# A change to a kernel

A Trainium2 kernel in raw Bass. Each change is traced through the code before it is run; then its result is given, and at the end why.

## The inputs

From the reference program:

~~~python
kernel_name = 'mk_perceiver_d1_seqx_r8_f3d151'
~~~

The reference program's inputs, by name, type and shape:

~~~text
x: float32 [32, 32, 256]
ctx_512: float32 [32, 257, 64]
L0_xattn_Wq: float32 [2048, 256]
L0_xattn_w_kc_q: float32 [16, 128, 192]
L0_xattn_w_kc_kv: float32 [16, 128, 64]
L0_xattn_W_qr: float32 [16, 192, 64]
L0_xattn_W_kr: float32 [16, 64, 64]
L0_xattn_Wo: float32 [256, 2048]
L0_attn_wq_codes: float32 [256, 2048]
L0_attn_wq_scales: float32 [8, 2048]
L0_attn_bq: float32 [2048]
L0_attn_wk_codes: float32 [256, 2048]
L0_attn_wk_scales: float32 [8, 2048]
L0_attn_bk: float32 [2048]
L0_attn_wv_codes: float32 [256, 2048]
L0_attn_wv_scales: float32 [8, 2048]
L0_attn_bv: float32 [2048]
L0_attn_wo_codes: float32 [2048, 256]
L0_attn_wo_scales: float32 [64, 256]
L0_attn_bo: float32 [256]
L0_ffn_router_weight: float32 [64, 256]
L0_ffn_gate_up_proj: float32 [64, 256, 192]
L0_ffn_down_proj: float32 [64, 96, 256]
~~~

## The kernel

This version passes the check below. Parts that the changes do not touch are left out, as marked.

~~~python
import concourse.bass as bass
from concourse import mybir
from contextlib import ExitStack
B, S, D = 32, 32, 256
NL, DC, DQ, R = 257, 64, 192, 64
H, HD = 16, 128
F = H * HD
E, I, TOPK, CAP = 64, 96, 8, 128
P = 128
T = B * S // P
BT = P // S
DCH = D // P
HP = H // 2
ROWS = BT * H * S // P
RB = ROWS // BT
QC = DQ // 2
GH = 4
GROUPS = H // GH
# ... lines 19 to 24 left out
XS = ["kt1", "kt2", "cT0", "kt3", "cT1", "hT", "kt0", "qa", "qb", "cT2", "cT3", "out"]
XSPLIT = ["kt1", "kt2", "kt3", "kt0", "qa", "qb"]
XNEXT = ("hT", "kt0", "qa", "qb")
# ... lines 28 to 44 left out
FOLD_PARTS = (0, 0, 2, 3)
PART0 = [sum(FOLD_PARTS[:g]) for g in range(GROUPS + 1)]
TILE_PARTS = dict(zip((0, 2, 3, 5, 6, 8, 9, 11, 12, 14, 15), range(PART0[GROUPS], PARTS)))
NPB = 6
BUFFER = [u % 3 for u in range(PART0[GROUPS])]
BUFFER += [(PART0[GROUPS] % 3 + n) % NPB for n in range(PARTS - PART0[GROUPS])]
# ... lines 51 to 56 left out
FREE = 1
def build(nc, x, ctx_in, Wq, kcq, kckv, Wqr, Wkr, Wo_x, codes, scales, bq, bk, bv, bo, rw, gup, dnp,
# ... lines 59 to 62 left out
    with ctx:
        def sb(name, shape, dt=f32):
            return ctx.enter_context(nc.sbuf_tensor(name, shape, dt))
        def sem(name):
            return ctx.enter_context(nc.semaphore(name))
        bank = [ctx.enter_context(nc.psum_tensor(f"bank{n}", [P, 512], f32)) for n in range(8)]
# ... lines 69 to 71 left out
        before = sb("before", [P, P], bf16)
# ... lines 73 to 79 left out
        X = sb("X", [P, T, D])
        M = sb("M", [P, DCH, H * DC])
        N = sb("N", [P, HP, D])
# ... lines 83 to 89 left out
        rwT = sb("rwT", [P, DCH, E])
        cosT = sb("cosT", [P, 3, DC])
        sinT = sb("sinT", [P, 3, DC])
        C = sb("C", [P, BT, 3, DC])
        Ct = sb("Ct", [P, BT, 3, DC])
        Cr = sb("Cr", [P, BT, 3, 2, DC])
# ... lines 96 to 98 left out
        h1T = sb("h1T", [P, DCH, P])
        qspace = sb("qspace", [P, BT * HP * S])
        q2 = [qspace[:, n * (BT * HP * S // 2):(n + 1) * (BT * HP * S // 2)].bitcast(f16).rearrange("p (b c s) -> p b c s", b=BT, c=HP)
# ... lines 102 to 107 left out
        On = sb("On", [P, 2, RB, DC])
# ... lines 109 to 119 left out
        def cut(n, parts=P):
            a = at[0]
            at[0] += n
            assert at[0] <= SPACE
            return space[0:parts, a:a + n]
        fWq = [cut(GH * D).rearrange("p (h d) -> p h d", h=GH) for _ in range(2)]
        fkq = [cut(GH * DQ).rearrange("p (h d) -> p h d", h=GH) for _ in range(2)]
        fqr = [cut(GH * 2 * R, QC).rearrange("p (h c d) -> p h c d", h=GH, c=2) for _ in range(2)]
        fkr = [cut(GH * R, DC).rearrange("p (h d) -> p h d", h=GH) for _ in range(2)]
        fkv = [cut(GH * DC).rearrange("p (h d) -> p h d", h=GH) for _ in range(2)]
        fWo = [cut(DCH * GH * HD).rearrange("p (c h d) -> p c h d", c=DCH, h=GH) for _ in range(2)]
        fqrT = cut(GH * 2 * QC, R).rearrange("p (h c d) -> p h c d", h=GH, c=2)
        fkrT = cut(GH * DC, R).rearrange("p (h d) -> p h d", h=GH)
        fWoT = cut(GH * D).rearrange("p (h d) -> p h d", h=GH)
        fkqT = qspace[0:QC, :].rearrange("p (h c d) -> p h c d", h=GH, c=2)
        cflat = cT[:, :, :].rearrange("p a b -> p (a b)")
        fG = cflat[0:QC, 0:GH * 2 * DC].rearrange("p (h c d) -> p h c d", h=GH, c=2)
        fQ = cflat[:, 512:512 + GH * DC].rearrange("p (h d) -> p h d", h=GH)
        at[0] = 0
        qS = cut(H * P).rearrange("p (h t) -> p h t", h=H)
        kS = cut(H * P).rearrange("p (h t) -> p h t", h=H)
        V = cut(F)
        oTh, oTl = (cut(H * P // 2).bitcast(f16).rearrange("p (h t) -> p h t", h=H) for _ in range(2))
        h2h, h2l = (cut(DCH * P // 2).bitcast(f16).rearrange("p (c t) -> p c t", c=DCH) for _ in range(2))
        h3T = cut(DCH * P).rearrange("p (c t) -> p c t", c=DCH)
        sS = cut(H * S).rearrange("p (h t) -> p h t", h=H)
        sT = cut(H * S).rearrange("p (h t) -> p h t", h=H)
        oh = cut(TOPK * E).rearrange("p (k e) -> p k e", k=TOPK)
        oh2 = cut(TOPK * E).rearrange("p (k e) -> p k e", k=TOPK)
# ... lines 149 to 173 left out
        ring = sb("ring", [P, NB * (DCH * 2 * I + D)])
        gu0 = ring[:, 0:NB * DCH * 2 * I].rearrange("p (n c f) -> p n c f", n=NB, c=DCH)
        dn0 = ring[0:I, NB * DCH * 2 * I:].rearrange("p (n d) -> p n d", n=NB)
        NW1 = NW - NB
        Wlf = Wl[:, :, :].rearrange("p u f -> p (u f)").bitcast(f32)
        gu1 = Wlf[:, 0:NW1 * DCH * 2 * I].rearrange("p (n c f) -> p n c f", n=NW1, c=DCH)
        dn1 = Wlf[0:I, NW1 * DCH * 2 * I:NW1 * (DCH * 2 * I + D)].rearrange("p (n d) -> p n d", n=NW1)
# ... lines 181 to 186 left out
        xeT = Wf[:, 0:768].rearrange("p (n c t) -> p n c t", n=NT, c=DCH)
# ... lines 188 to 193 left out
        TBANK = (bank[0], bank[1], bank[6])
        GBANK = (bank[2], bank[3], bank[7])
        etok = sb("etok", [P, NYE], u32)
        ysum = [space[:, n * TOPK * D:(n + 1) * TOPK * D] for n in range(5)]
        ysum += [M[:, :, :].rearrange("p a b -> p (a b)"), N[:, :, :].rearrange("p a b -> p (a b)"),
# ... lines 199 to 204 left out
        rest_in = [sem("fold_rest_in0"), sem("fold_rest_in1")]
# ... lines 206 to 214 left out
        f_a, f_b, f_ta, f_td, f_g, f_gd, f_n, f_na, f_q, f_qd, f_m, f_md = (sem(n) for n in (
# ... lines 216 to 218 left out
        xd = [sem("x_drained0"), sem("x_drained1")]
        x_high = sem("x_high")
# ... lines 221 to 228 left out
        e_t, e_tc, e_gu, e_silu, e_h, e_dn, e_ye = (sem(n) for n in (
            "e_transposed", "e_xT_ready", "e_gate_up", "e_silu", "e_hidden", "e_down", "e_out_ready"))
        e_pick, y_link, y_ready = sem("e_picked"), sem("y_link"), sem("y_ready")
        passed = sem("passed")
        def alone(e):
            e.sem_inc(passed, 1)
# ... lines 235 to 240 stand in the diff
        def spos(name, j, more=1):
            name = name[:2] if name[:2] == "wo" else name
            n = SS.index(name)
            if name in BEFORE:
                j = j + 1
            return n % 2, j * (len(SS) // 2) + n // 2 + more
        LAST_BANK = {**{f"{w}{n}": n for w in "qk" for n in range(4)}, **{f"pv{n}": n for n in range(4)},
                     "v0": 4, "v1": 5, "v2": 4, "v3": 5, "wo": 4}
        LAST_USER = {"k0": "q0", "k1": "q1", "k3": "q3", "v3": "v1", "log": "hT"}
        LAST_FREE = ("q0", "q1", "q2", "q3", "v0", "v1", "pv0", "pv1", "pv2", "pv3")
        def sbank(name, j):
            name = name[:2] if name[:2] == "wo" else name
            if isinstance(j, int) and j == T - 1 and name in LAST_BANK:
                return bank[LAST_BANK[name]]
            return SBANK[SS.index(name) % 2]
        def high_count(name, i):
            return (i if name in XNEXT else i + 1) * len(XSPLIT) + XSPLIT.index(name) + 1
        def wait_pos(e, sems, pos):
            e.wait_ge(sems[pos[0]], pos[1] + (FREE if sems in (xd, sd) else 0))
        def part_of(w, u):
            return w[:, u // 2, 1024 * (u % 2):1024 * (u % 2) + 1024]
        def q_halves(name, parity, half, src):
            a = 4 * (name == "qb")
            dst = q2[parity][DC * half:DC * half + DC, :, a:a + 4, :].rearrange("p b c s -> p c b s")
            return dst, src[DC * parity:DC * parity + DC, :].rearrange("p (c b s) -> p c b s", c=4, b=BT)
        @block.sync
        def _(e):
            def load_fold_first(g):
                half = g % 2
                hs = slice(g * GH, g * GH + GH)
                fs = slice(g * GH * HD, (g + 1) * GH * HD)
                if g >= 2:
                    e.wait_ge(f_a, g - 1)
                for c in range(2):
                    e.dma_start(fqr[half][:, :, c], Wqr[hs, c * QC:(c + 1) * QC, :].rearrange("h q r -> q h r")).then_inc(rope_in[half], 16)
                e.dma_start(fkr[half], Wkr[hs].rearrange("h d r -> d h r")).then_inc(rope_in[half], 16)
                if g >= 2:
                    e.wait_ge(f_b, g - 1)
                e.dma_start(fkq[half], kcq[hs].rearrange("h k q -> k h q")).then_inc(fold_in[half], 16)
                for c in range(DCH):
                    e.dma_start(fWo[half][:, c], Wo_x[c * P:(c + 1) * P, fs].rearrange("p (h k) -> p h k", h=GH)).then_inc(fold_in[half], 16)
            def load_fold_rest(g):
                half = g % 2
                hs = slice(g * GH, g * GH + GH)
                fs = slice(g * GH * HD, (g + 1) * GH * HD)
                if g >= 2:
                    e.wait_ge(f_m, g - 1)
                e.dma_start(fkv[half], kckv[hs].rearrange("h k d -> k h d")).then_inc(rest_in[half], 16)
                e.dma_start(fWq[half], Wq[fs, :].rearrange("(h k) d -> k h d", h=GH)).then_inc(rest_in[half], 16)
            def load_part(u):
# ... lines 291 to 293 left out
                elif n >= 3:
                    e.wait_ge(f_m, GROUPS)
# ... lines 296 to 310 left out
            def load_context(i):
# ... lines 312 to 314 left out
                e.dma_start(C[:, :, 2, :], ctx_in[bs, 2 * P, :].unsqueeze(0).to_broadcast([P, BT, DC])).then_inc(ctx_ld, 16)
# ... lines 316 to 362 left out
            e.wait_ge(h3_free, T + FREE)
# ... lines 364 to 380 left out
        def _(e):
# ... lines 382 to 401 left out
            def rope_products(i):
# ... lines 403 to 408 left out
                e.tensor_tensor(Ct[:, :, :, half:DC], C[:, :, :, 0:half],
                                sinT[:, :, half:DC].unsqueeze(1).to_broadcast([P, BT, 3, half]), ALU.mult).then_inc(rope_link, 1)
                e.wait_ge(rope_link, i * 3 + 2)
                e.tensor_tensor(C[:, :, :, :], C[:, :, :, :],
                                cosT[:, :, :].unsqueeze(1).to_broadcast([P, BT, 3, DC]), ALU.mult).then_inc(rope_link, 1)
            def rope_sums(i, b):
                e.wait_ge(rope_link, i * 3 + 3)
                if not isinstance(i, int) or i > 0:
# ... lines 417 to 420 left out
            def last_rows(i, b):
# ... lines 422 to 424 left out
                e.tensor_tensor(On[:, b % 2], Cr[:, b, 2, 0, :].unsqueeze(1).to_broadcast([P, RB, DC]),
                                pr[:, RB * (b % 2):RB * (b % 2) + RB, NL - 1:NL].to_broadcast([P, RB, DC]),
# ... lines 427 to 433 left out
            def scattered(j):
                e.wait_ge(scat, j * (16 * TOPK) + 16 * TOPK)
                e.sem_inc(h3_free, 1)
# ... lines 437 to 442 left out
            for u in range(PART0[GROUPS]):
# ... lines 444 to 485 left out
        def _(e):
            e.dma_start(rwr, rw).then_inc(rw_in, 16)
            for n, bias in enumerate((bq, bk, bv)):
                e.dma_start(brows[H * n:H * n + H, :], bias.rearrange("(h p) -> h p", p=P)).then_inc(bias_in, 16)
            e.dma_start(obias[:, :], bo.unsqueeze(0).to_broadcast([P, D])).then_inc(obias_in, 16)
            e.dma_start(cosT[:, :, :], rope_cos).then_inc(tab_in, 16)
            e.dma_start(sinT[:, :, :], rope_sin).then_inc(tab_in, 16)
# ... lines 493 to 511 stand in the diff
                elif name in ("qa", "qb"):
                    for n in range(2):
                        dst, s = q_halves(name, n, n, src)
                        ins = e.copy(dst, s)
                    ins.then_inc(x_high, 1)
                    return
                elif name[:2] == "kt":
                    e.copy(KTh[:, int(name[2]) % 2, 0:NL], src[:, 0:NL]).then_inc(x_high, 1)
                    return
                else:
                    b = int(name[2])
                    dst, s = cT[:, :, S * b:S * b + S], src[:, 0:D].rearrange("p (c t) -> p c t", c=HP)
                e.copy(dst, s).then_inc(xd[bk_], 1)
            def exp_row(i, r):
                e.wait_ge(maxed, i * ROWS + r + 1)
                if r % RB == 0:
# ... lines 528 to 530 left out
                    elif not isinstance(i, int) or i > 0:
                        e.wait_ge(on_ready, i * BT + (b - 1))
                s = r % (2 * RB)
                e.activation(pr[:, s, :], bank[r % 2][:, 0:NL], ACT.Exp, bias=nmax[:, s:s + 1],
                             accum_out=rsum[:, s:s + 1]).then_inc(expd, 1)
            def copy_row(i, r):
# ... lines 537 to 539 left out
                e.copy(pT[:, r % 2], bank[2][:, 0:2 * P].rearrange("p (c t) -> p c t", c=2)).then_inc(pt_ready, 1)
            def s_use(name, j):
                bk_, need = spos(name, j)
                src = sbank(name, j)
                if name == "rT":
                    e.wait_ge(sf[bk_], need)
                    e.copy(h3T, src[:, 0:D].rearrange("p (c t) -> p c t", c=DCH)).then_inc(sd[bk_], 1)
                elif name == "hT":
                    e.wait_ge(sf[bk_], need)
                    e.copy(h2h, src[:, 0:D].rearrange("p (c t) -> p c t", c=DCH)).then_inc(s_high, 1)
                elif name[0] == "v":
                    e.wait_ge(sf[bk_], need)
                    e.mul(V[:, 512 * int(name[1]):512 * int(name[1]) + 512], src[:, :], 1.0 / WS).then_inc(sd[bk_], 1)
                elif name[:2] == "pv":
                    e.wait_ge(sf[bk_], need)
                    g = int(name[2])
                    e.copy(oTh[:, 4 * g:4 * g + 4, :], src[:, :].rearrange("p (h t) -> p h t", h=4)).then_inc(s_high, 1)
# ... lines 557 to 562 left out
            def spread(j, q):
                e.wait_ge(sT_ready, j + 1)
                qs = slice(32 * q, 32 * q + 32)
                e.copy(diag[qs, :, qs], sT[qs]).then_inc(diag_ready, 1)
            def tile(i, j, m, last=False):
# ... lines 568 to 572 left out
                for r in range(STEPS):
                    if i is not None:
# ... lines 575 to 578 left out
                        for name in X_AT.get(r, ()):
                            if name in XNEXT and not last:
                                x_use(name, i + 1)
                            elif name not in XNEXT and name != "out":
                                x_use(name, i)
                        if isinstance(i, int) and i == 0 and r in TILE_PARTS:
                            part_high(TILE_PARTS[r])
                    if r == 13:
                        uses(ACT_BEHIND[r])
                    if j is not None and r in SPREAD_AT and (i is not None or SPREAD_AT[r] < 2):
# ... lines 589 to 597 stand in the diff
            for j in range(1, T - 2):
                tile(j + 1, j, j - 1)
            tile(T - 1, T - 2, T - 3, last=True)
            tile(None, T - 1, T - 2)
            tile(None, None, T - 1)
            def expert_copy(ex):
                e.wait_ge(e_t, ex + 1)
                e.copy(xeT[:, ex % NT], TBANK[ex % NT][:, 0:D].rearrange("p (c t) -> p c t", c=DCH)).then_inc(e_tc, 1)
# ... lines 606 to 613 left out
        def _(e):
            e.memset(count[:, :], 0.0).then_inc(zeroed, 1)
            e.wait_ge(rw_t, 1)
            e.tensor_copy(rwT[:, :, :], bank[7][:, 0:DCH * E].rearrange("p (c n) -> p c n", c=DCH)).then_inc(rwT_ready, 1)
            e.tensor_copy(bqk[:, :, :], bank[7][:, P:P + 2 * H].rearrange("p (n h) -> p n h", n=2)).then_inc(rwT_ready, 1)
            e.tensor_copy(bvT[:, :], bank[7][:, P + 2 * H:P + 3 * H]).then_inc(rwT_ready, 1)
# ... lines 620 to 641 left out
            def all_stats(half):
                if half == 0:
                    e.wait_ge(x_in, 16)
                    for t in range(T):
                        e.bn_stats(st0[:, t, :], X[:, t, :]).then_inc(n_link, 1)
                    e.wait_ge(n_link, T)
                    for t in range(T):
                        e.bn_aggr(mv0[:, t, :], st0[:, t, :]).then_inc(n_link, 1)
                else:
                    e.wait_ge(n_link, 2 * T)
                    done["n"] = 2 * T
                    var, y, t = mv0[:, :, 1], rs0[:, 0, :], rs0[:, 1, :]
                    root_guess(var, y, t, "n", 0)
                    for _ in range(NEWTON):
                        link(e.tensor_tensor(t, y, y, ALU.mult), "n", 0)
                        link(e.scalar_tensor_tensor(t, t, -0.5, var, ALU.mult, ALU.mult), "n", 0)
                        link(e.scalar_tensor_tensor(y, t, 1.5, y, ALU.add, ALU.mult), "n", 0)
            def part_mul(u):
                e.wait_ge(w_in[BUFFER[u]], 80 * BUFFER[:u + 1].count(BUFFER[u]))
                e.scalar_tensor_tensor(parts[BUFFER[u]][:, 0], parts[BUFFER[u]][:, 0], WS, parts[BUFFER[u]][:, 1], ALU.mult, ALU.mult).then_inc(w_mul, 1)
            def rope_copies(g):
                e.wait_ge(f_a, g + 1)
# ... lines 664 to 688 stand in the diff
                link(e.bn_stats(st[:, :], src), which, base)
                alone(e)
                link(e.bn_aggr(mv[:, :], st[:, :]), which, base)
            def norm_root(which, base, mv, rs):
                root_guess(mv[:, 1:2], rs[:, 0:1], rs[:, 1:2], which, base)
                root_steps(mv[:, 1:2], rs[:, 0:1], rs[:, 1:2], which, base, (0,))
            def norm_apply(dst, t, which, base, mv, rs, ready):
                src = X[:, bass.ds(t, 1), :].rearrange("p o d -> p (o d)")
                root_steps(mv[:, 1:2], rs[:, 0:1], rs[:, 1:2], which, base, range(1, NEWTON))
# ... lines 698 to 704 stand in the diff
                    ins = e.tensor_tensor(KTl[:, b, 0:NL], src[:, 0:NL], KTh[:, b, 0:NL], ALU.subtract)
                else:
                    for n in range(2):
                        high, s = q_halves(name, n, n, src)
                        ins = e.tensor_tensor(q_halves(name, n, 1 - n, src)[0], s, high, ALU.subtract)
                ins.then_inc(xd[bk_], 1)
            def max_row(i, r):
                e.wait_ge(scored, i * ROWS + r + 1)
                s = r % (2 * RB)
                e.tensor_reduce(nmax[:, s:s + 1], bank[r % 2][:, 0:NL], AX.X, ALU.max, negate=True).then_inc(maxed, 1)
            def normalise(i, b):
                e.wait_ge(summed, i * ROWS + RB * (b + 1))
                e.wait_ge(last_ready, i * BT + b + 1)
                link(e.tensor_tensor(On[:, b % 2], bank[3][:, 0:RB * DC].rearrange("p (r d) -> p r d", r=RB),
# ... lines 719 to 721 left out
                e.tensor_tensor(On[:, b % 2], On[:, b % 2], rinv[:, s:s + RB].unsqueeze(2).to_broadcast([P, RB, DC]),
                                ALU.mult).then_inc(on_ready, 1)
            def x_out(i):
                bk_, need = xpos("out", i)
                e.wait_ge(xf[bk_], need)
                src = X[:, bass.ds(i, 1), :].rearrange("p o d -> p (o d)")
                e.tensor_tensor(src, src, XBANK[bk_][:, 0:D], ALU.add).then_inc(xd[bk_], 1)
                e.wait_ge(xd[bk_], need + FREE)
# ... lines 730 to 737 left out
            def s_use(name, j):
                bk_, need = spos(name, j)
                src = sbank(name, j)
                if name[0] in "qk":
                    e.wait_ge(sf[bk_], need)
                    g, w = int(name[1]), int(name[0] == "k")
                    e.scalar_tensor_tensor((qS, kS)[w][:, 4 * g:4 * g + 4, :], src[:, :].rearrange("p (h t) -> p h t", h=4), 1.0 / WS,
                                           bqk[:, w, 4 * g:4 * g + 4].unsqueeze(2).to_broadcast([P, 4, P]), ALU.mult, ALU.add).then_inc(sd[bk_], 1)
                elif name == "sc":
                    e.wait_ge(sf[bk_], need)
                    s3 = src[:, :].rearrange("p (h t) -> p h t", h=H)
                    link(e.tensor_reduce(smax[:, :], s3, AX.X, ALU.max), "s", j)
                    e.tensor_tensor(sS, s3, smax[:, :].unsqueeze(2).to_broadcast([P, H, S]), ALU.subtract).then_inc(sd[bk_], 1)
                    e.wait_ge(sd[bk_], need + FREE)
                    e.nop().then_inc(shifted, 1)
                elif name == "hT":
                    e.wait_ge(s_high, j * 5 + 1)
                    e.tensor_tensor(h2l, src[:, 0:D].rearrange("p (c t) -> p c t", c=DCH), h2h, ALU.subtract).then_inc(sd[bk_], 1)
                elif name[:2] == "pv":
                    g = int(name[2])
                    e.wait_ge(s_high, j * 5 + g + 2)
                    e.tensor_tensor(oTl[:, 4 * g:4 * g + 4, :], src[:, :].rearrange("p (h t) -> p h t", h=4),
                                    oTh[:, 4 * g:4 * g + 4, :], ALU.subtract).then_inc(sd[bk_], 1)
                elif name == "log":
                    e.wait_ge(sf[bk_], need)
                    e.tensor_copy(lg[:, :], src[:, 0:E]).then_inc(sd[bk_], 1)
                    e.wait_ge(sd[bk_], need + FREE)
# ... lines 765 to 768 left out
                elif name == "pos":
                    e.wait_ge(sf[bk_], need)
                    link(e.tensor_tensor(sv[:, :], src[:, 0:E], slot0[:, :], ALU.add), "r", j)
                    e.scalar_tensor_tensor(sv2[:, :], src[:, 0:E], float(CAP), sv[:, :], ALU.is_lt, ALU.mult).then_inc(sd[bk_], 1)
                    e.wait_ge(sd[bk_], need + FREE)
# ... lines 774 to 792 left out
            def self_out(j):
                bk_, need = spos("wo", j)
                src = sbank("wo", j)
                e.wait_ge(sf[bk_], need)
                src2 = X[:, bass.ds(j, 1), :].rearrange("p o d -> p (o d)")
                e.scalar_tensor_tensor(src2, src[:, 0:D], 1.0 / WS, src2, ALU.mult, ALU.add).then_inc(sd[bk_], 1)
                e.wait_ge(sd[bk_], need + FREE)
# ... lines 800 to 804 left out
            def obias_out():
                bk_, need = spos("wo", -1)
                e.wait_ge(sf[bk_], need)
                e.wait_ge(obias_in, 16)
                e.scalar_tensor_tensor(obias[:, :], SBANK[bk_][:, 0:D], 1.0 / WS, obias[:, :], ALU.mult, ALU.add).then_inc(sd[bk_], 1)
                e.wait_ge(sd[bk_], need + FREE)
            def self_out_norm(j):
                e.wait_ge(h3_free, j + FREE)
# ... lines 813 to 817 left out
            def next_h1(i):
                e.tensor_scalar(h1[:, :], X[:, bass.ds(i, 1), :].rearrange("p o d -> p (o d)"),
                                mv0[:, bass.ds(i, 1), 0:1].rearrange("p o d -> p (o d)"), rs0[:, 0, bass.ds(i, 1)],
                                ALU.subtract, ALU.mult).then_inc(h1_ready, 1)
            def tile(i, j, m, last=False):
# ... lines 823 to 828 left out
                for r in range(STEPS):
                    if i is not None:
# ... lines 831 to 834 left out
                        for name in X_LOW_AT.get(r, ()):
                            if name not in XNEXT:
                                x_low(name, i)
                            elif not last:
                                x_low(name, i + 1)
                        if r == 8 and not last:
                            next_h1(i + 1)
                        if isinstance(i, int) and i == 0 and r in TILE_PARTS:
                            part_mul(TILE_PARTS[r])
# ... lines 844 to 848 left out
                    if isinstance(j, int) and j == 0 and r == 4:
# ... lines 850 to 880 left out
                    if m is not None and r == 14 and i is not None:
                        weigh(m)
                    if m is not None and r == 15:
                        place(m)
                        if i is None:
                            counted(m)
# ... lines 887 to 901 stand in the diff
            e.tensor_scalar(pairs, pair0[:, :], float(-PAIRS - P * TOPK), None, ALU.add).then_inc(zeroed, 1)
            e.wait_ge(zeroed, 3)
            for j in range(1, T - 2):
                tile(j + 1, j, j - 1)
            tile(T - 1, T - 2, T - 3, last=True)
# ... lines 907 to 916 left out
            def weighted(ex):
# ... lines 918 to 923 left out
                e.tensor_scalar(ye[:, m], bank[4 + ex % 2][:, 0:D], pick[:, ex % NT, 0:1], None, ALU.mult).then_inc(e_ye, 1)
# ... lines 925 to 941 left out
        def _(e):
            for s in (xd[0], xd[1], sd[0], sd[1]):
                e.sem_inc(s, FREE)
            e.wait_ge(consts, 2)
            e.wait_ge(rw_in, 16)
            for c in range(DCH):
                ins = e.transpose(bank[7][:, c * E:(c + 1) * E], rwr[:, c * P:(c + 1) * P], ident[0:E, 0:E])
            e.wait_ge(bias_in, 48)
            e.transpose(bank[7][:, P:P + 3 * H], brows, ident[0:3 * H, 0:3 * H]).then_inc(rw_t, 1)
            e.wait_ge(rwT_ready, 3)
            def rope_transposes(g):
                e.wait_ge(rope_in[g % 2], 48 * (g // 2) + 48)
                if g:
                    e.wait_ge(f_td, 3 * g)
                for h in range(GH):
                    for c in range(2):
                        e.transpose(bank[2 + h // 2][0:R, (2 * (h % 2) + c) * QC:(2 * (h % 2) + c + 1) * QC], fqr[g % 2][:, h, c, :], ident[0:QC, 0:QC])
                    ins = e.transpose(bank[4][0:R, h * DC:(h + 1) * DC], fkr[g % 2][:, h, :], ident[0:DC, 0:DC])
                ins.then_inc(f_a, 1)
            def transposes(g):
                e.wait_ge(fold_in[g % 2], 48 * (g // 2) + 48)
                if g:
                    e.wait_ge(f_qd, g)
                    e.wait_ge(f_na, g)
                for h in range(GH):
                    p, o = h // 2, 256 * (h % 2)
                    for c in range(2):
# ... lines 969 to 1006 stand in the diff
                    e.matmul(dst, ah, bl, start=False, stop=False)
                    ins = e.matmul(dst, al, bh, start=False, stop=last and n == len(terms) - 1)
# ... lines 1009 to 1016 stand in the diff
                        ins = e.transpose(dst[:, c * P:(c + 1) * P], h1[:, c * P:(c + 1) * P], ident[:, :])
                elif name in ("qa", "qb"):
                    wait_pos(e, xd, xpos("hT", i))
                    for n in range(4):
                        c = n + 4 * (name == "qb")
                        for k in range(DCH):
                            ins = e.matmul(dst[:, n * P:(n + 1) * P], M[:, k, c * P:(c + 1) * P], h1T[:, k, :], start=k == 0, stop=k == DCH - 1)
                elif name[:2] == "kt":
                    b = int(name[2])
                    e.wait_ge(roped, i * (2 * BT) + 2 * b + 2)
                    for c in range(3):
                        ins = e.transpose(dst[:, c * P:(c + 1) * P], Cr[:, b, c].rearrange("p t d -> p (t d)"), ident[:, :])
                elif name[:2] == "cT":
                    b = int(name[2])
                    e.wait_ge(on_ready, i * BT + b + 1)
                    for g in range(2):
                        ins = e.transpose(dst[:, g * P:(g + 1) * P], On[:, b % 2, 2 * g:2 * g + 2, :].rearrange("p r d -> p (r d)"), ident[:, :])
                else:
                    wait_pos(e, xd, xpos("cT3", i))
                    for c in range(HP):
                        ins = e.matmul(dst[:, 0:D], cT[:, c, :], N[:, c, :], start=c == 0, stop=c == HP - 1)
                ins.then_inc(xf[bk_], 1)
            def score_row(i, r):
                b, g = r // RB, r % RB // 2
                if r % RB == 0:
                    wait_pos(e, xd, xpos(f"kt{b}", i))
                if r in (0, 2):
                    wait_pos(e, xd, xpos("qb" if r else "qa", i))
                e.wait_ge(expd, i * ROWS + r - 1 if r else i * ROWS)
                Q = q2[r % 2][:, b, 4 * g:4 * g + 4, :].rearrange("p c s -> p (c s)")
                e.matmul(bank[r % 2][:, 0:NL], Q, KTh[:, b % 2, 0:NL], start=True, stop=False)
                e.matmul(bank[r % 2][:, 0:NL], Q, KTl[:, b % 2, 0:NL], start=False, stop=True).then_inc(scored, 1)
            def transpose_row(i, r):
                e.wait_ge(expd, i * ROWS + r + 1)
                e.wait_ge(pt_ready, i * ROWS + r)
                for c in range(2):
                    ins = e.transpose(bank[2][:, c * P:(c + 1) * P], pr[:, r % (2 * RB), c * P:(c + 1) * P], ident[:, :])
                ins.then_inc(transposed, 1)
            def sum_row(i, r):
# ... lines 1056 to 1059 left out
                o = DC * (r % RB)
                for c in range(2):
                    ins = e.matmul(bank[3][:, o:o + DC], pT[:, r % 2, c, :], Cr[:, b, c, 0, :], start=c == 0, stop=c == 1)
                ins.then_inc(summed, 1)
            def s_use(name, j):
                bk_, need = spos(name, j)
                dst = sbank(name, j)
                last = isinstance(j, int) and j == T - 1
                if name == "log" and isinstance(j, int) and j == T - 2:
                    wait_pos(e, sd, spos("hT", j + 1))
# ... lines 1070 to 1078 left out
                elif name not in ("wo1", "wo2", "wo3"):
                    e.wait_ge(sd[bk_], need - 1 + FREE)
                if name in ("hT", "rT"):
                    e.wait_ge(h2_ready if name == "hT" else h3_ready, j + 1)
                    src = h2 if name == "hT" else h3
                    for c in range(DCH):
                        ins = e.transpose(dst[:, c * P:(c + 1) * P], src[:, c * P:(c + 1) * P], ident[:, :])
                elif name[0] in "qk":
                    wait_pos(e, sd, spos("hT", j))
                    w = 2 * (name[0] == "k")
                    for n in range(4):
                        h = 4 * int(name[1]) + n
                        ins = split(dst[:, n * P:(n + 1) * P], [(Wh[:, w + k, h * HD:(h + 1) * HD], Wl[:, w + k, h * HD:(h + 1) * HD],
                                                                 h2h[:, k, :], h2l[:, k, :]) for k in range(DCH)])
                elif name == "sc":
                    wait_pos(e, sd, spos("k3", j))
                    for h in range(H):
                        for q in range(4):
                            qs = slice(32 * q, 32 * q + 32)
                            ins = e.matmul(dst[qs, h * S:(h + 1) * S], qS[:, h, qs], kS[:, h, qs], start=True, stop=True, tile_position=(0, 32 * q))
                elif name[0] == "v":
                    o = 512 * int(name[1])
                    ins = split(dst[:, :], [(h2h[:, k, :], h2l[:, k, :], Wh[:, 4 + k, o:o + 512], Wl[:, 4 + k, o:o + 512])
                                            for k in range(DCH)])
                elif name[:2] == "pv":
                    e.wait_ge(diag_ready, j * 4 + 4)
                    wait_pos(e, sd, spos("v3", j))
                    for n in range(4):
                        h = 4 * int(name[2]) + n
                        ins = e.matmul(dst[:, n * P:(n + 1) * P], V[:, h * HD:(h + 1) * HD], diag[:, h, :], start=True, stop=True)
                elif name[:2] == "wo":
# ... lines 1110 to 1112 left out
                    ins = split(dst[:, 0:D], [(oTh[:, h, :], oTl[:, h, :], Wh[:, 6 + h // 8, (h % 8) * D:(h % 8 + 1) * D],
                                               Wl[:, 6 + h // 8, (h % 8) * D:(h % 8 + 1) * D]) for h in range(a, a + 4)],
                                first=a == 0, last=a == 12)
                elif name == "log":
                    wait_pos(e, sd, spos("rT", j))
                    for k in range(DCH):
                        ins = e.matmul(dst[:, 0:E], h3T[:, k, :], rwT[:, k, :], start=k == 0, stop=k == DCH - 1)
                elif name == "pos":
                    e.wait_ge(mask_ready, j + 1)
                    e.matmul(dst[:, 0:E], before[:, :], mask[:, :], start=True, stop=False)
                    ins = e.matmul(dst[:, 0:E], ones16[:, :], count[:, :], start=False, stop=True)
                if name not in ("wo0", "wo1", "wo2"):
                    ins.then_inc(sf[bk_], 1)
            def fill(n):
                for _ in range(n):
                    e.matmul(bank[3][:, 0:256], KTh[:, 0, 0:P], KTh[:, 1, 0:256], start=True, stop=True)
            def obias_sum(name):
                bk_, need = spos("wo", -1)
                dst = SBANK[bk_]
                if name == "wo0":
                    e.wait_ge(sd[bk_], need - 1 + FREE)
# ... lines 1134 to 1136 left out
                ins = split(dst[:, 0:D], [(bvh[:, h:h + 1].to_broadcast([P, P]), bvl[:, h:h + 1].to_broadcast([P, P]),
# ... lines 1138 to 1142 left out
            def skip(name, j):
                bk_, need = spos(name, j)
                e.wait_ge(sd[bk_], need - 1 + FREE)
                e.sem_inc(sf[bk_], 1)
                e.sem_inc(sd[bk_], 1)
            def x_skip(name, i):
                bk_, need = xpos(name, i)
                e.wait_ge(xd[bk_], need - 1 + FREE)
                e.sem_inc(xf[bk_], 1)
                e.sem_inc(xd[bk_], 1)
            def tile(i, j, m, last=False):
                def uses(names):
                    for name in names:
# ... lines 1156 to 1158 left out
                        elif name[:2] == "wo" and isinstance(j, int) and j == 0:
                            obias_sum(name)
                        elif name not in ("wo0", "wo1", "wo2") and (j is not None or m is not None):
                            skip(name, m + 1 if j is None else j - 1)
                for r in range(STEPS):
                    if i is not None:
                        if r < ROWS:
                            score_row(i, r)
                        if 2 <= r <= ROWS + 1:
# ... lines 1168 to 1173 stand in the diff
                            elif not last:
                                x_use(name, i + 1)
                            else:
                                x_skip(name, i + 1)
                    if i is None and j is not None and r == 17:
                        fill(8)
# ... lines 1180 to 1187 stand in the diff
                tile(j + 1, j, j - 1)
            tile(T - 1, T - 2, T - 3, last=True)
            tile(None, T - 1, T - 2)
            tile(None, None, T - 1)
            def expert_t(ex):
                n = ex % NB
                e.wait_ge(xe_in[n], 16 * (ex // NB + 1))
                for c in range(DCH):
                    ins = e.transpose(TBANK[ex % NT][:, c * P:(c + 1) * P], xe[:, n, c * P:(c + 1) * P], ident[:, :])
                ins.then_inc(e_t, 1)
            def expert_gate_up(ex):
# ... lines 1199 to 1201 left out
                for half in range(2):
                    for c in range(DCH):
                        ins = e.matmul(GBANK[ex % NT][0:I, half * P:(half + 1) * P], gu[n][:, c, half * I:(half + 1) * I], xeT[:, ex % NT, c, :],
                                       start=c == 0, stop=c == DCH - 1)
                ins.then_inc(e_gu, 1)
            def expert_down(ex):
# ... lines 1208 to 1210 left out
                e.matmul(bank[4 + ex % 2][:, 0:D], hh[:, ex % NT], dn[ex % NW], start=True, stop=True).then_inc(e_dn, 1)
# ... lines 1212 to 1225 left out
def rope_tables():
    import numpy as np
    inv = (np.float32(1.0) / np.float32(10000.0) ** (np.arange(0, DC, 2, dtype=np.float32) / np.float32(DC))).astype(np.float32)
    f = np.arange(NL, dtype=np.float32)[:, None] * inv[None, :]
    sin, cos = (np.repeat(t.astype(np.float32), 2, axis=-1) for t in (np.sin(f), np.cos(f)))
    sin = np.concatenate([-sin[:, :DC // 2], sin[:, DC // 2:]], axis=-1)
# ... lines 1232 to 1253 left out
~~~

## The check

Each version is built for the chip and then run in the instruction-level simulator with its race detector on. The run must end, and the outputs must be finite and agree with the reference within bounds. A version can fail by a data race, a semaphore race, a deadlock, NaN or inf, wrong values, a read of memory that it has not written, or a refusal by the build. The simulator fills memory that was never written with NaN and refuses most reads of bytes that still belong to an earlier tile.

## Change 1, to the kernel above

~~~diff
--- before.py
+++ after.py
@@ -235,6 +235,11 @@
         block = ctx.enter_context(nc.Block())
         XBANK = (bank[4], bank[5])
         SBANK = (bank[6], bank[7])
+        X0_BANK = {"hT": 2, "kt0": 3, "qa": 4, "qb": 6}
+        def xbank(name, i):
+            if isinstance(i, int) and i == 0 and name in XNEXT:
+                return bank[X0_BANK[name]]
+            return XBANK[XS.index(name) % 2]
         def xpos(name, i, more=1):
             n, i = XS.index(name), i if name in XNEXT else i + 1
             return n % 2, i * (len(XS) // 2) + n // 2 + more
@@ -493,19 +498,9 @@
             def part_high(u):
                 e.wait_ge(w_mul, u + 1)
                 e.copy(part_of(Wh, u), parts[BUFFER[u]][:, 0]).then_inc(w_high, 1)
-            for g in range(GROUPS):
-                e.wait_ge(f_b, g + 1)
-                for p in range(2):
-                    e.copy(fkqT[:, 2 * p:2 * p + 2], bank[p][0:QC, :].rearrange("p (h c d) -> p h c d", h=2, c=2)).then_inc(f_ta, 1)
-                for p in range(2):
-                    e.copy(fWoT[:, 2 * p:2 * p + 2], bank[5 + p][:, :].rearrange("p (h d) -> p h d", h=2)).then_inc(f_ta, 1)
-                e.wait_ge(f_n, g + 1)
-                e.copy(N[:, 2 * g:2 * g + 2, :], bank[5][:, :].rearrange("p (c d) -> p c d", c=2)).then_inc(f_na, 1)
-                for u in range(PART0[g], PART0[g + 1]):
-                    part_high(u)
             def x_use(name, i):
                 bk_, need = xpos(name, i)
-                src = XBANK[bk_]
+                src = xbank(name, i)
                 e.wait_ge(xf[bk_], need)
                 if name == "hT":
                     dst, s = h1T[:, :, :], src[:, 0:D].rearrange("p (c t) -> p c t", c=DCH)
@@ -589,9 +584,21 @@
                         spread(j, SPREAD_AT[r])
                     if r != 13:
                         uses(ACT_BEHIND.get(r, ()))
-            e.sem_inc(x_high, XSPLIT.index("kt0"))
-            for name in XNEXT:
-                x_use(name, 0)
+            for g in range(GROUPS):
+                e.wait_ge(f_b, g + 1)
+                for p in range(2):
+                    e.copy(fkqT[:, 2 * p:2 * p + 2], bank[p][0:QC, :].rearrange("p (h c d) -> p h c d", h=2, c=2)).then_inc(f_ta, 1)
+                for p in range(2):
+                    e.copy(fWoT[:, 2 * p:2 * p + 2], bank[5 + p][:, :].rearrange("p (h d) -> p h d", h=2)).then_inc(f_ta, 1)
+                if g == GROUPS - 1:
+                    e.sem_inc(x_high, XSPLIT.index("kt0"))
+                    for name in XNEXT[:-1]:
+                        x_use(name, 0)
+                e.wait_ge(f_n, g + 1)
+                e.copy(N[:, 2 * g:2 * g + 2, :], bank[5][:, :].rearrange("p (c d) -> p c d", c=2)).then_inc(f_na, 1)
+                for u in range(PART0[g], PART0[g + 1]):
+                    part_high(u)
+            x_use(XNEXT[-1], 0)
             tile(0, None, None)
             e.wait_ge(zeroed, 2)
             tile(1, 0, None)
@@ -664,25 +671,6 @@
                 for p in range(2):
                     e.tensor_copy(fqrT[:, 2 * p:2 * p + 2], bank[2 + p][0:R, 0:4 * QC].rearrange("p (h c d) -> p h c d", h=2, c=2)).then_inc(f_td, 1)
                 e.tensor_copy(fkrT, bank[4][0:R, 0:GH * DC].rearrange("p (h d) -> p h d", h=GH)).then_inc(f_td, 1)
-            rope_copies(0)
-            for g in range(GROUPS):
-                left = list(range(PART0[g], PART0[g + 1]))
-                e.wait_ge(f_g, g + 1)
-                e.tensor_copy(fG, bank[7][0:QC, :].rearrange("p (h c d) -> p h c d", h=GH, c=2)).then_inc(f_gd, 1)
-                if g < GROUPS - 1:
-                    rope_copies(g + 1)
-                if len(left) > 2:
-                    part_mul(left.pop(0))
-                e.wait_ge(f_q, g + 1)
-                e.tensor_copy(fQ, bank[0][:, 0:GH * DC].rearrange("p (h d) -> p h d", h=GH)).then_inc(f_qd, 1)
-                if len(left) > 1:
-                    part_mul(left.pop(0))
-                e.wait_ge(f_m, g + 1)
-                e.tensor_copy(M[:, :, GH * DC * g:GH * DC * (g + 1)], bank[7][:, :].rearrange("p (c n) -> p c n", c=DCH)).then_inc(f_md, 1)
-                for u in left:
-                    part_mul(u)
-                if g in (1, 2):
-                    all_stats(g - 1)
             def norm_stats(t, which, base, st, mv):
                 src = X[:, bass.ds(t, 1), :].rearrange("p o d -> p (o d)")
                 alone(e)
@@ -698,7 +686,7 @@
                 e.tensor_scalar(dst[:, 0:D], src, mv[:, 0:1], rs[:, 0:1], ALU.subtract, ALU.mult).then_inc(ready, 1)
             def x_low(name, i):
                 bk_, need = xpos(name, i)
-                src = XBANK[bk_]
+                src = xbank(name, i)
                 e.wait_ge(x_high, high_count(name, i))
                 if name[:2] == "kt":
                     b = int(name[2]) % 2
@@ -887,15 +875,37 @@
                 assert i is None or done["x"] == XLINKS, done
                 assert j is None or done["s"] == SLINKS, done
                 assert m is None or done["r"] == RLINKS, done
+            rope_copies(0)
+            for g in range(GROUPS):
+                left = list(range(PART0[g], PART0[g + 1]))
+                e.wait_ge(f_g, g + 1)
+                e.tensor_copy(fG, bank[7][0:QC, :].rearrange("p (h c d) -> p h c d", h=GH, c=2)).then_inc(f_gd, 1)
+                if g < GROUPS - 1:
+                    rope_copies(g + 1)
+                if g == GROUPS - 1:
+                    for name in XNEXT[1:-1]:
+                        x_low(name, 0)
+                if len(left) > 2:
+                    part_mul(left.pop(0))
+                e.wait_ge(f_q, g + 1)
+                e.tensor_copy(fQ, bank[0][:, 0:GH * DC].rearrange("p (h d) -> p h d", h=GH)).then_inc(f_qd, 1)
+                if len(left) > 1:
+                    part_mul(left.pop(0))
+                e.wait_ge(f_m, g + 1)
+                e.tensor_copy(M[:, :, GH * DC * g:GH * DC * (g + 1)], bank[7][:, :].rearrange("p (c n) -> p c n", c=DCH)).then_inc(f_md, 1)
+                if g in (1, 2):
+                    all_stats(g - 1)
+                if g == 2:
+                    next_h1(0)
+                for u in left:
+                    part_mul(u)
+            x_low(XNEXT[-1], 0)
             e.sem_inc(h3_free, FREE)
             e.wait_ge(iotas, 2)
             e.wait_ge(rwT_ready, 3)
             e.tensor_copy(bvh[:, :], bvT[:, :]).then_inc(bv_split, 1)
             e.wait_ge(bv_split, 1)
             e.tensor_tensor(bvl[:, :], bvT[:, :], bvh[:, :], ALU.subtract).then_inc(bv_split, 1)
-            next_h1(0)
-            for name in ("kt0", "qa", "qb"):
-                x_low(name, 0)
             tile(0, None, None)
             tile(1, 0, None)
             e.wait_ge(zero_out, 16 * (E // 8))
@@ -969,38 +979,6 @@
                         e.transpose(bank[p][0:QC, o + c * P:o + (c + 1) * P], fkq[g % 2][:, h, c * QC:(c + 1) * QC], ident[:, :])
                         ins = e.transpose(bank[5 + p][:, o + c * P:o + (c + 1) * P], fWo[g % 2][:, c, h, :], ident[:, :])
                 ins.then_inc(f_b, 1)
-            rope_transposes(0)
-            transposes(0)
-            for g in range(GROUPS):
-                e.wait_ge(f_td, g * 3 + 3)
-                if g:
-                    e.wait_ge(f_md, g)
-                for h in range(GH):
-                    for c in range(2):
-                        ins = e.matmul(bank[7][0:QC, (2 * h + c) * DC:(2 * h + c + 1) * DC], fqrT[:, h, c, :], fkrT[:, h, :], start=True, stop=True)
-                ins.then_inc(f_g, 1)
-                if g < GROUPS - 1:
-                    rope_transposes(g + 1)
-                e.wait_ge(f_gd, g + 1)
-                e.wait_ge(f_ta, g * 4 + 4)
-                for h in range(GH):
-                    for c in range(2):
-                        ins = e.matmul(bank[0][:, h * DC:(h + 1) * DC], fkqT[:, h, c, :], fG[:, h, c, :], start=c == 0, stop=c == 1)
-                ins.then_inc(f_q, 1)
-                e.wait_ge(rest_in[g % 2], 32 * (g // 2) + 32)
-                for h in range(GH):
-                    q = DC * (h % 2)
-                    ins = e.matmul(bank[5][q:q + DC, (h // 2) * D:(h // 2 + 1) * D], fkv[g % 2][:, h, :], fWoT[:, h, :], start=True, stop=True)
-                ins.then_inc(f_n, 1)
-                e.wait_ge(f_qd, g + 1)
-                for h in range(GH):
-                    for c in range(DCH):
-                        ins = e.matmul(bank[7][:, c * 256 + h * DC:c * 256 + (h + 1) * DC], fWq[g % 2][:, h, c * P:(c + 1) * P], fQ[:, h, :], start=True, stop=True)
-                ins.then_inc(f_m, 1)
-                if g < GROUPS - 1:
-                    transposes(g + 1)
-            e.wait_ge(f_md, GROUPS)
-            e.wait_ge(f_na, GROUPS)
             def split(dst, terms, first=True, last=True):
                 for n, (ah, al, bh, bl) in enumerate(terms):
                     e.matmul(dst, ah, bh, start=first and n == 0, stop=False)
@@ -1009,8 +987,9 @@
                 return ins
             def x_use(name, i):
                 bk_, need = xpos(name, i)
-                dst = XBANK[bk_]
-                e.wait_ge(xd[bk_], need - 1 + FREE)
+                dst = xbank(name, i)
+                if not (isinstance(i, int) and i == 0 and name == "qb"):
+                    e.wait_ge(xd[bk_], need - 1 + FREE)
                 if name == "hT":
                     e.wait_ge(h1_ready, i + 1)
                     for c in range(DCH):
@@ -1168,6 +1147,9 @@
                             transpose_row(i, r - 2)
                         if 3 <= r <= ROWS + 2:
                             sum_row(i, r - 3)
+                        if isinstance(i, int) and i == 0 and r == 2:
+                            for name in XS[XS.index("qb") + 1:]:
+                                x_skip(name, -1)
                         for name in X_AT.get(r, ()):
                             if name not in XNEXT:
                                 x_use(name, i)
@@ -1180,8 +1162,42 @@
                     uses(BEHIND.get(r, ()))
                     if i is None and j is None and r in FILL_AT:
                         fill(FILL_AT[r])
-            for name in XS:
-                (x_use(name, 0) if name in XNEXT else x_skip(name, -1))
+            rope_transposes(0)
+            transposes(0)
+            for g in range(GROUPS):
+                e.wait_ge(f_td, g * 3 + 3)
+                if g:
+                    e.wait_ge(f_md, g)
+                for h in range(GH):
+                    for c in range(2):
+                        ins = e.matmul(bank[7][0:QC, (2 * h + c) * DC:(2 * h + c + 1) * DC], fqrT[:, h, c, :], fkrT[:, h, :], start=True, stop=True)
+                ins.then_inc(f_g, 1)
+                if g < GROUPS - 1:
+                    rope_transposes(g + 1)
+                else:
+                    for name in XS[:XS.index("qb")]:
+                        (x_use(name, 0) if name in XNEXT else x_skip(name, -1))
+                e.wait_ge(f_gd, g + 1)
+                e.wait_ge(f_ta, g * 4 + 4)
+                for h in range(GH):
+                    for c in range(2):
+                        ins = e.matmul(bank[0][:, h * DC:(h + 1) * DC], fkqT[:, h, c, :], fG[:, h, c, :], start=c == 0, stop=c == 1)
+                ins.then_inc(f_q, 1)
+                e.wait_ge(rest_in[g % 2], 32 * (g // 2) + 32)
+                for h in range(GH):
+                    q = DC * (h % 2)
+                    ins = e.matmul(bank[5][q:q + DC, (h // 2) * D:(h // 2 + 1) * D], fkv[g % 2][:, h, :], fWoT[:, h, :], start=True, stop=True)
+                ins.then_inc(f_n, 1)
+                e.wait_ge(f_qd, g + 1)
+                for h in range(GH):
+                    for c in range(DCH):
+                        ins = e.matmul(bank[7][:, c * 256 + h * DC:c * 256 + (h + 1) * DC], fWq[g % 2][:, h, c * P:(c + 1) * P], fQ[:, h, :], start=True, stop=True)
+                ins.then_inc(f_m, 1)
+                if g < GROUPS - 1:
+                    transposes(g + 1)
+            e.wait_ge(f_md, GROUPS)
+            e.wait_ge(f_na, GROUPS)
+            x_use("qb", 0)
             tile(0, None, None)
             tile(1, 0, None)
             for j in range(1, T - 2):
~~~

### Trace

1. Hunks in diff order.
- `xbank` is added, sending the tile-0 uses of `XNEXT` to banks 2, 3, 4 and 6 (hT, kt0, qa, qb).
- ACT: the fold loop moves below `tile`. At g=3 it runs `x_use` for hT, kt0 and qa after the `f_ta` copies and before `f_n`. qb follows the loop.
- ACT and DVE now take `src` from `xbank`.
- DVE: the fold loop moves. At g=3 it runs `x_low` for kt0 and qa before `f_q`. `next_h1(0)` comes at g=2, and `x_low` of qb after the loop.
- PE: the fold loop moves. At g=3, after `f_g`, it does the skips up to cT1 plus hT, kt0 and qa. qb comes after `f_md` and `f_na` and drops its `xd` wait. The skips for cT2, cT3 and out move to tile 0, r=2.

2. `xd`/`xf` counts. `xpos` gives parity n%2 and count i*6+n//2+1, and FREE=1 seeds each `xd`.
- kt1: waits xd0>=1, leaves 2. kt2: waits xd1>=1, leaves 2.
- cT0: xd0 becomes 3. kt3: xd1 becomes 3. cT1: xd0 becomes 4.
- hT: need 3, waits xd1>=3, `xf[1]` goes to 3, and the ACT drain makes xd1 4.
- kt0: need 4, waits xd0>=4, and its `x_low` makes xd0 5.
- qa: need 4, waits xd1>=4, and its `x_low` makes xd1 5.
- qb: need 5 with no own xd0 wait. `xf[0]` is raised only by PE, and DVE runs kt0 low before qb low, so xd0 goes 5 then 6 in order.
- At r=2, cT2 waits xd1>=5, cT3 waits xd0>=6, and out waits xd1>=6. The totals are xd0=7 and xd1=7, as kt1 of tile 0 needs (7-1+1=7).
The counts agree. Whether `X_AT` names anything before r=2 is in lines left out.

3. `x_high`: `sem_inc(x_high, 3)`, then kt0 makes 4, qa 5 and qb 6. `high_count` asks for 4, 5 and 6. Consistent.

4. Are banks 2, 3 and 4 free when PE writes them at g=3? `rope_transposes(3)` filled them in the g=2 trip. PE passes `e.wait_ge(f_td, g * 3 + 3)` = 12, which is DVE's last copy of bank 4, before hT. They are free.

5. Bank 6 for qb: the last fold user is `transposes(3)`, read by ACT and covered by `e.wait_ge(f_ta, 16)`. The later PE score row r=2 waits for qb's position, xd0>=6, so a later SBANK use on PE follows DVE's read. Bank 2 is next written by `transpose_row(0, 0)`; PE had passed xd1>=4 in qa. Bank 3 is next written by `sum_row(0, 0)` at r=3, after `score_row(0, 0)` waited xd0>=5. Bank 4 is next written by kt1, after the out skip waited xd1>=6. No bank conflict here.

6. Does qa read unfinished columns of `M`? qa uses c=0..3, columns 0..511, written by groups 0 and 1 (256 each). PE passed `e.wait_ge(f_md, 3)` at g=3. qb uses columns 512..1023 and runs after `f_md` >= 4. Both reads are covered.

7. `next_h1(0)` at g=2 follows `all_stats(1)` on DVE. h1 gets written before PE's hT through `h1_ready` >= 1. Whether the last `link` of the statistics waits internally is not printed. In the old code other DVE work stood between them, so this stays open, and `link` is not shown.

8. Where do qa's results land? `q2[n]` is `qspace[:, n * 512:(n + 1) * 512].bitcast(f16)`, since BT*HP*S = 4*8*32 = 1024 words. The fold operand is `fkqT = qspace[0:QC, :]`, partitions 0..95 and all 1024 words (4 heads * 2 * 128). The two names therefore share bytes. For qa (a=0) ACT writes `q2[parity][DC * half:DC * half + DC, :, 0:4, :]` with n=0 (partitions 0..63 of words 0..511) and n=1 (partitions 64..127 of words 512..1023). DVE writes the opposite partition halves. Each of these overlaps partitions 0..95.

9. When is `fkqT` of g=3 last read? It is read in PE's `e.matmul(bank[0][:, h * DC:(h + 1) * DC], fkqT[:, h, c, :], fG[:, h, c, :], ...)`, ended by `ins.then_inc(f_q, 1)`, value 4. Formerly PE itself issued qa after this, and `xf` carried the order to ACT and DVE.

10. Which wait orders the new writes after that read? PE's new order at g=3 is: fG matmuls, hT, kt0, qa (`xf[1]`=4), then `f_gd` and `f_ta`, then the fQ matmuls. ACT's order is: `fkqT` copies, `fWoT` copies, hT, kt0, then qa with the single wait `e.wait_ge(xf[bk_], need)` = xf1>=4. That is met before PE has issued the fQ matmuls. ACT's next fold wait, `e.wait_ge(f_n, g + 1)`, is after qa. DVE's `x_low("qa", 0)` waits only `x_high` >= 5, and its `e.wait_ge(f_q, g + 1)` stands below it. PE's `f_ta` >= 16 was raised before ACT's qa write, so it does not order the two the other way either.

11. So ACT and DVE write f16 q values over words of `fkqT` that PE's fQ matmuls for group 3 are about to read or are reading, with no edge in either direction. The Trainium skill's architecture page says that engines run independently and meet only at semaphores, and that unsynchronised access to the same memory is a hazard. This missing order exists on every schedule. The early release is also practical: qa's completion lets ACT start its copy while PE goes straight on to the fQ matmuls.

12. Other aliases: fG and fQ live in `cT`, which none of hT, kt0 and qa writes. `h1T` is its own tensor. `KTh` and `KTl` storage lies in lines left out.

13. Could the simulation stop earlier on a cycle? PE's kt0 waits `roped` >= 2 from Pool, while ACT's `part_high(2..4)` and DVE's `part_mul` for group 3 now stand behind kt0. If Pool ran its loop `for u in range(PART0[GROUPS])` (5 parts) before the rope of tile 0, the three could wait in a ring. The body of that loop and the rope calls are left out, so this remains only a possibility.

14. Ranking: the overlap of `q2` with `fkqT` is certain from printed lines and would be caught as unordered accesses in SBUF. The Pool ring is possible and would come earlier, but no printed line supports it. Wrong values in `M` for group 3 would only follow from the same race. The forecast is a data race on `qspace`, between the qa writes by ACT or DVE and PE's read of `fkqT`.

Verdict before the run: it fails with a data race (chance of passing: 4 in 100).

### Result

The version failed with a data race.

~~~text
RaceCondition: Single-core race (core 0)
WRITE(qspace) without proper synchronization with prior op READ(qspace) which is PE instruction #221, but this WRITE is only synchronized with PE instructions through #220.
Prior Instruction I-5799 :  PE Matmult wait:S[f_act_copied]>=16 out=[dt.float32@bank0_set:[[512, 128], [1, 64]]] in=[dt.float32@cT_set:[[1024, 96], [1, 64]], dt.float32@qspace_set:[[1024, 96], [1, 128]]] start_tensor_calc=True stop_tensor_calc=False tile_size=(128, 128) tile_position=(0, 0) 
Current Instruction I-1527 : ACT TensorCopy wait:S[x_filled1]>=4 out=[dt.float16@qspace_set:[[2048, 64], [32, 4], [256, 4], [1, 32]]] in=[dt.float32@bank4_set:[[512, 64], [1, 512]]] 
~~~

## Trying a fix

Steps 8 to 11 found this. PE #221, waiting f_act_copied>=16, is an fQ matmul reading qspace as fkqT; ACT's qa copy from bank4 waits only x_filled1>=4, covering PE through #220. A wait on f_q before qa supplies the edge, for DVE too through x_high.

~~~diff
--- before.py
+++ after.py
@@ -594,4 +594,6 @@
                     e.sem_inc(x_high, XSPLIT.index("kt0"))
                     for name in XNEXT[:-1]:
+                        if name == "qa":
+                            e.wait_ge(f_q, g + 1)
                         x_use(name, 0)
                 e.wait_ge(f_n, g + 1)
~~~

f_q reaches 4 only after the last fkqT read, so ACT's qa writes, and DVE's behind x_high>=5, follow it. No ring appears: those matmuls need f_gd and f_ta, both raised before DVE and ACT reach qa, and f_qd is needed only later. No count changes. The remaining risk is a fault this race hid, such as an alias of KTh or KTl, which has no printed support. Chance of passing: 83 in 100.

The patched version passed the check.

The pass confirms that the missing edge ran from the group-3 `fkqT` reads to the qa writes, and shows no hidden second fault in the simulator; the patched version was not run on a chip. The wait cures the fault. It gives up the overlap of qa's copies with the fQ matmuls, while PE's early qa stays. Placing qa behind ACT's `e.wait_ge(f_n, g + 1)` would also order it, later than needed.

## Why change 1 failed

The deciding rule, from the Trainium skill's architecture page, is that engines are ordered only by semaphores. An increment on a PE matmul vouches for PE's matmuls up to its own instruction, not for those that PE issues afterwards. Before the change PE issued qa after all fold matmuls, and matmuls complete in program order, so `xf` covered the reads. A chip could be harmed too: ACT may overwrite `fkqT` words that later heads' matmuls still need, spoiling `M` (not run).

The trace in hindsight. Steps 8 to 11 decided it. Step 10 is false in "That is met before PE has issued the fQ matmuls": nothing fixes that order, and in the message the PE read is the prior operation. Its finding of no edge in either direction holds.

Step 13 rested on left-out Pool lines. The patched version keeps kt0 ahead of the parts of group 3 and ends, so that ring does not occur in the simulator. Step 7's doubt about `link`, step 2's about `X_AT` and step 12's about `KTh` storage also rested on left-out lines. The pass leaves no fault there that the check sees.

To carry over. When an instruction group is moved ahead of another on one engine, list each buffer that its consumers on other engines will write, resolve aliases such as `q2` and `fkqT` in `qspace`, and check that the consumer's waits still cover every earlier access to those bytes.
